# A change to a kernel

A Trainium2 kernel in raw Bass. Each change is traced through the code before it is run; then its result is given, and at the end why.

## The inputs

From the reference program:

~~~python
kernel_name = 'mk_macaron_d2_jaxref_r8_58c84e'
~~~

The reference program's inputs, by name, type and shape:

~~~text
L0_attn_x: float32 [32, 256, 128]
L0_attn_W_qkv: float32 [384, 128]
L0_attn_b_qkv: float32 [384]
L0_ffn_router_w: float32 [128, 8]
L0_ffn_w1: float32 [8, 128, 512]
L0_ffn_b1: float32 [8, 512]
L0_ffn_w2: float32 [8, 512, 128]
L0_ffn_b2: float32 [8, 128]
L0_ffn_gamma: float32 [8, 128]
L0_ffn_beta: float32 [8, 128]
L1_attn_w_q: float32 [128, 1024]
L1_attn_w_k: float32 [128, 1024]
L1_attn_w_v: float32 [128, 1024]
L1_attn_w_o: float32 [1024, 128]
L1_attn_rel_bias_table: float32 [32, 16]
L1_ffn_w_gate: float32 [352, 128]
L1_ffn_w_up: float32 [352, 128]
L1_ffn_w_down: float32 [128, 352]
~~~

## The kernel

This version passes the check below. Parts that the changes do not touch are left out, as marked.

~~~python
from contextlib import ExitStack
import numpy as np
import concourse.bass as bass
import concourse.mybir as mybir
F32 = mybir.dt.float32
F16 = mybir.dt.float16
I32 = mybir.dt.int32
U32 = mybir.dt.uint32
ALU = mybir.AluOpType
ACT = mybir.ActivationFunctionType
AX = mybir.AxisListType
P = 128
D = 128
SEQ = 256
BATCH = 32
TOKENS = BATCH * SEQ
TILES = TOKENS // P
GT = 4
GROUPS = TILES // GT
GN = GT * P
SEQ_TILES = SEQ // P
# ... lines 22 to 25 left out
class Memory:
    def __init__(self, nc, stack, prefix, clears=True):
        self.nc, self.stack, self.prefix = nc, stack, prefix
        self.sems = []
        if clears:
            stack.callback(self.clear)
# ... lines 32 to 35 left out
                def _(sp):
                    for sem in self.sems:
                        sp.sem_clear(sem)
    def sb(self, name, shape, dtype=F32):
        return self.stack.enter_context(self.nc.sbuf_tensor(self.prefix + name, shape, dtype))
    def ps(self, name, shape, dtype=F32):
        return self.stack.enter_context(self.nc.psum_tensor(self.prefix + name, shape, dtype))
    def sem(self, name):
        self.sems.append(self.stack.enter_context(self.nc.semaphore(self.prefix + name)))
        return self.sems[-1]
class Chain:
    def __init__(self, eng, sem):
        self.eng, self.sem, self.n = eng, sem, 0
# ... lines 49 to 51 left out
    def link(self, ins):
        self.n += 1
        ins.then_inc(self.sem, 1)
        self.eng.wait_ge(self.sem, self.n)
# ... lines 56 to 64 left out
    for _ in range(NEWTON_STEPS):
        newton_step(v, chain, y, var, t)
class LayerNorm:
    def __init__(self, mem, rows, eps):
        self.rows, self.eps = rows, eps
        self.stats = mem.sb("ln_stats", [P, rows, 6])
        self.mv = mem.sb("ln_mean_var", [P, rows, 2])
        self.var = mem.sb("ln_var", [P, rows])
        self.tmp = mem.sb("ln_tmp", [P, rows])
        self.rstd = mem.sb("ln_rstd", [P, rows])
    PARTS = 2 + NEWTON_STEPS
    def statistics(self, v, chain, x, first_part=0):
# ... lines 77 to 95 left out
    def normalise(self, v, z, x):
        for r in range(self.rows):
            ins = v.tensor_scalar(z(r), x(r), self.mv[:, r, 0:1], self.rstd[:, r:r + 1], ALU.subtract, ALU.mult)
        return ins
def loop_groups(eng, first, last, body):
    if last > first:
        with eng.Fori(first, last) as i:
            body(i)
def there(i, n):
    return not isinstance(i, int) or 0 <= i + n < GROUPS
# ... lines 106 to 111 left out
def decay_attention(nc, name, x_res, ident, wqkv_dram, bqk_dram, bv_dram, decay_dram, combine):
    with ExitStack() as stack:
# ... lines 114 to 123 left out
        sT = m.sb("sT", [P, GROUP_SEQS, 3 * P])
# ... lines 125 to 131 stand in the diff
        v_ps = m.ps("v_ps", [P, GT, D])
        s_ps = [m.ps(f"s_ps{b}", [P, 512]) for b in range(GROUP_SEQS)]
        o_ps = m.ps("o_ps", [P, GT, D])
        loaded = m.sem("loaded")
        link = m.sem("link")
# ... lines 137 to 144 left out
        block = stack.enter_context(nc.Block())
        @block.sync
        def _(sp):
            sp.dma_start(wqkv[:], wqkv_dram).then_inc(loaded, 16)
# ... lines 149 to 154 stand in the diff
            def statistics(i):
                if combine:
# ... lines 157 to 221 left out
        def _(pe):
# ... lines 223 to 263 left out
            pe.wait_ge(loaded, 64)
            turn(0)
# ... lines 266 to 275 stand in the diff
TOP_K = 2
EXPERT_Z_SCALE = 2.0 ** 8
W1_SCALE = 2.0 ** 6
# ... lines 279 to 294 stand in the diff
        w = {key: m.sb(key, shape, dtype) for key, shape, dtype in (
# ... lines 296 to 300 left out
            ("gamma", [P, EXPERTS, D], F32),
            ("beta", [P, EXPERTS, D], F32),
# ... lines 303 to 312 stand in the diff
        w1 = m.sb("w1", [P, EXPERTS, CHUNKS, P])
        router = m.sb("router", [P, EXPERTS])
        expert_ids = m.sb("expert_ids", [P, EXPERTS])
        region_start = m.sb("region_start", [P, EXPERTS])
        block_ids = m.sb("block_ids", [1, BLOCKS])
# ... lines 318 to 325 stand in the diff
        top_at = m.sb("top_at", [P, STEP, 8], U32)
        top_id = m.sb("top_id", [P, STEP, TOP_K])
        spread = m.sb("spread", [P, TILES])
        tanh = m.sb("tanh", [P, TILES])
        hot = m.sb("hot", [P, TILES, TOP_K, EXPERTS])
# ... lines 331 to 334 left out
        row = m.sb("row", [P, TILES, TOP_K])
        target = [m.sb(f"target{b}", [P, STEP, TOP_K], U32) for b in range(2)]
        tail = m.sb("tail", [1, EXPERTS], I32)
        ln = LayerNorm(m, STEP, 1e-5)
        shift = m.sb("shift", [P, STEP])
        count = m.sb("count", [P, EXPERTS])
# ... lines 341 to 353 stand in the diff
        n_ps = m.ps("n_ps", [P, EXPERTS])
        loaded, link = m.sem("loaded"), m.sem("link")
        stats_ready, z_ready, z_turned, zT_ready = m.sem("stats_ready"), m.sem("z_ready"), m.sem("z_turned"), m.sem("zT_ready")
        logits_done, both_ready, counted = m.sem("logits_done"), m.sem("both_ready"), m.sem("counted")
# ... lines 358 to 367 stand in the diff
                behind_first()
            loop_groups(eng, 1, STEPS // 2 - 1, pair)
            pair(STEPS // 2 - 1)
        def behind(j, s, n):
            return not isinstance(j, int) or 0 <= 2 * j + s + n < STEPS
        @block.sync
        def _(sp):
            sp.dma_start(router[:], a["router"]).then_inc(loaded, 16)
            sp.dma_start(expert_ids[:], a["expert_ids"].partition_broadcast(P)).then_inc(loaded, 16)
# ... lines 377 to 382 stand in the diff
            for key in ("b2", "gamma", "beta"):
                sp.dma_start(w[key][:], a[key].partition_broadcast(P)).then_inc(weights_loaded, 16)
            sp.wait_ge(weights_loaded, 16 * 6)
# ... lines 386 to 394 stand in the diff
            def statistics(i, first):
# ... lines 396 to 400 left out
            def choose(j, s):
                i = j * 2 + s
                tiles = bass.ds(i * STEP, STEP)
# ... lines 404 to 423 left out
                chain.link(ins)
# ... lines 425 to 431 stand in the diff
                    if behind(j, s, 1):
                        statistics(j * 2 + s + 1, False)
                    choose(j, s)
            def keep_low_w1():
                for e in range(EXPERTS):
                    v.wait_ge(w1_ready, 2 * e + 1)
                    v.scalar_tensor_tensor(w["w1_low"][:, e, :, :], w1[:, e, :, :], W1_SCALE, w["w1_high"][:, e, :, :],
                                           ALU.mult, ALU.subtract).then_inc(w1_ready, 1)
            def tables():
                chain.link(v.tensor_tensor(count[:], taken[:], region_start[:], ALU.subtract))
                chain.link(v.tensor_scalar(count_int[:], count[:], float(BLOCK_ROWS - 1), None, ALU.add))
                chain.link(v.tensor_scalar(count_int[:], count_int[:], BLOCK_ROWS.bit_length() - 1, None, ALU.logical_shift_right))
# ... lines 444 to 473 stand in the diff
            v.tensor_copy(tail[:], taken[0:1, :]).then_inc(tail_ready, 1)
            tables()
            v.wait_ge(tanh_ready, 1)
            v.tensor_scalar(w["gate"][:, 0, :], tanh[:], -0.25, 0.25, ALU.mult, ALU.add)
            chain.link(v.tensor_scalar(w["gate"][:, 1, :], tanh[:], 0.25, 0.25, ALU.mult, ALU.add))
        @block.scalar
        def _(act):
            def normalise(j, s):
                i = j * 2 + s
                act.wait_ge(stats_ready, i + 1)
# ... lines 484 to 492 stand in the diff
                    act.activation(zT[:, half * GN:(half + 1) * GN], t_ps[half][:], ACT.Copy).then_inc(zT_ready, 1)
            def pair(j):
# ... lines 495 to 500 stand in the diff
                for e in range(EXPERTS):
                    if e > 0:
                        act.wait_ge(w1_ready, 2 * e)
                    act.activation(w["w1_high"][:, e, :, :], w1[:, e, :, :], ACT.Copy, scale=W1_SCALE).then_inc(w1_ready, 1)
# ... lines 505 to 508 left out
        def _(pe):
            def turn_and_route(j, s):
                i = j * 2 + s
# ... lines 512 to 518 stand in the diff
                    for r in range(half * GT, (half + 1) * GT):
# ... lines 520 to 530 left out
            def pair(j):
                for s in range(2):
                    turn_and_route(j, s)
                    count_before(j * 2 + s)
# ... lines 535 to 538 left out
        def _(pool):
            def pair(j):
# ... lines 541 to 563 stand in the diff
        t_ps = [m.ps(f"t_ps{b}", [P, BLOCK_ROWS]) for b in range(SET)]
        h_ps = [m.ps(f"h_ps{b}", [P, 2, BLOCK_ROWS]) for b in range(CHUNKS // 2)]
# ... lines 566 to 579 stand in the diff
            loop_groups(eng, first, SETS // 2 - 1, pair)
            pair(SETS // 2 - 1)
        def behind(j, s, n):
            return not isinstance(j, int) or 0 <= 2 * j + s + n < SETS
        def first_set(n):
            return isinstance(n, int) and n == 0
        def expert(eng, n, b):
# ... lines 587 to 606 stand in the diff
                    if behind(j, s, 2):
                        sp.wait_ge(z_turned, n * SET + SET)
                        sp.sem_inc(carried, 1)
# ... lines 610 to 624 stand in the diff
                pe.wait_ge(z_loaded[s], nth * SET_LOADS + SET_LOADS)
# ... lines 626 to 632 stand in the diff
                pe.wait_ge(low_ready, n * SET + (b + 1))
                for half in range(HALVES):
                    if not (first_set(n) and b == 0):
                        pe.wait_ge(h_ready, (n * SET + b) * HALVES + (half + 1 - HALVES))
# ... lines 637 to 672 left out
        def _(act):
# ... lines 674 to 687 left out
            def pair(j):
# ... lines 689 to 703 left out
        def _(v):
# ... lines 705 to 709 left out
            def residual(n, s):
                v.wait_ge(o_done, n + 1)
# ... lines 712 to 722 stand in the diff
            def pair(j):
                chain.restart()
                for s in range(2):
# ... lines 726 to 729 left out
                    if behind(j, s, 2):
# ... lines 731 to 737 stand in the diff
                for b in range(SET):
                    keep_low(n, b)
# ... lines 740 to 822 stand in the diff
# ... lines 823 to 831 left out
PAIR = 2
class Fp4:
    def __init__(self, mem, name, width):
        self.width, self.blocks = width, width // FP4_BLOCK
        self.peak = mem.sb(name + "_peak", [P, self.blocks])
        self.scale = mem.sb(name + "_scale", [P, self.blocks])
        self.inverse = mem.sb(name + "_inverse", [P, self.blocks])
        self.ratio = mem.sb(name + "_ratio", [P, width])
        self.power = mem.sb(name + "_power", [P, width])
        self.steps = mem.sb(name + "_steps", [P, width])
# ... lines 842 to 874 left out
        self.scale = mem.sb(name + "_scale", [P, self.blocks])
# ... lines 876 to 906 left out
    def __init__(self, m, w_up_gate, w_down, ident, a):
        self.w_up_gate, self.w_down, self.ident, self.a = w_up_gate, w_down, ident, a
        self.rows = m.sb("rows", [P, self.HALVES + INNER])
        self.quant = Fp4(m, "w", self.HALVES + INNER)
        self.t_ps = [m.ps(f"w_ps{n}", [P, CHUNK_COUNT * P]) for n in range(3)]
        self.loaded, self.zeroed, self.quantised = m.sem("w_loaded"), m.sem("w_zeroed"), m.sem("w_quantised")
        self.turned, self.kept = m.sem("w_turned"), m.sem("w_kept")
    def load(self, sp):
        sp.wait_ge(self.zeroed, 1)
        for n, w in enumerate((self.a["w_gate"], self.a["w_up"])):
            for c, (at, rows_here) in enumerate(INNER_CHUNKS):
                col = (n * CHUNK_COUNT + c) * P
                sp.dma_start(self.rows[0:rows_here, col:col + P], w[at:at + rows_here, :]).then_inc(self.loaded, 16)
        sp.dma_start(self.rows[:, self.HALVES:self.HALVES + INNER], self.a["w_down"]).then_inc(self.loaded, 16)
# ... lines 921 to 935 left out
        for c, (at, size) in enumerate(INNER_CHUNKS):
# ... lines 937 to 943 left out
        for c, (_, size) in enumerate(INNER_CHUNKS):
# ... lines 945 to 965 left out
        link, pad_ready, stats_ready = m.sem("link"), m.sem("pad_ready"), m.sem("stats_ready")
# ... lines 967 to 972 left out
        stored, carried = m.sem("stored"), m.sem("carried")
        block = stack.enter_context(nc.Block())
# ... lines 975 to 979 left out
            def store(i):
                sp.wait_ge(o_free, i + 2)
                sp.sem_inc(carried, 1)
                sp.dma_start(out_dram[:, bass.ds(i * GT, GT), :], x_res[:, bass.ds(i * GT, GT), :]).then_inc(stored, 16)
# ... lines 984 to 1204 left out
D_HEAD = 64
BUCKETS = 32
MAX_DISTANCE = 128
HUGE = float(np.finfo(np.float32).max)
QUAD = 4
QUADS = HEADS // QUAD
PROBS = 4
# ... lines 1212 to 1230 left out
        self.loaded, self.picked, self.kept = m.sem("table_loaded"), m.sem("picked"), m.sem("vec_kept")
        self.written, self.skewed, self.bias_ready = m.sem("vec_written"), m.sem("skewed"), m.sem("bias_ready")
    def load(self, sp):
        sp.dma_start(self.table[:], self.a["bias_table"]).then_inc(self.loaded, 16)
        sp.dma_start(self.bucket_of[:], self.a["bucket_of"]).then_inc(self.loaded, 16)
# ... lines 1236 to 1253 left out
def combine_and_prepare(nc, name, x_res, ident, bias, w_up_gate, w_down, norms, combine, a):
    with ExitStack() as stack:
        m = Memory(nc, stack, name)
        weights = Fp4Weights(m, w_up_gate, w_down, ident, a)
# ... lines 1258 to 1270 stand in the diff
            weights.turn(pe)
        @block.scalar
        def _(act):
# ... lines 1274 to 1299 stand in the diff
        wqT = m.sb("wqT", [P, HEADS // 2, D])
# ... lines 1301 to 1321 left out
        t_ps = [m.ps(f"t_ps{b}", [P, SEQ_TILES, SEQ]) for b in range(2)]
# ... lines 1323 to 1325 left out
        loaded, link = m.sem("loaded"), m.sem("link")
# ... lines 1327 to 1336 left out
        block = stack.enter_context(nc.Block())
# ... lines 1338 to 1487 left out
            def normalise(i):
                for r in range(GT):
                    t = bass.ds(i * GT + r, 1)
                    ins = act.activation(z[:, r:r + 1, :], x_res[:, t, :], ACT.Identity, bias=shift[:, t], scale=norms.rstd[:, t])
                ins.then_inc(z_ready, 1)
# ... lines 1493 to 1569 left out
            def normalise(i, k):
                pool.wait_ge(inverse_ready, i * GROUP_UNITS + (k + 1))
                pool.tensor_tensor(prob[k % PROBS][:], prob[k % PROBS][:],
                                   inverse[k % PROBS][:].unsqueeze(2).to_broadcast([P, SEQ_TILES, SEQ]), ALU.mult)\
                    .then_inc(prob_ready, 1)
# ... lines 1575 to 1702 left out
def build(nc, a, out):
    x_dram = a["x"].rearrange("(t p) d -> p t d", p=P)
    out_dram = out.rearrange("(t p) d -> p t d", p=P)
    per = TILES // STREAM_PARTS
    with ExitStack() as stack:
        m = Memory(nc, stack, "top_", clears=False)
        x_res = m.sb("x_res", [P, TILES, D])
        ident = m.sb("ident", [P, P])
        stream_in = m.sem("stream_in")
        with nc.Block() as block:
            @block.sync
            def _(sp):
                for n in range(STREAM_PARTS):
                    sp.dma_start(x_res[:, n * per:(n + 1) * per, :], x_dram[:, n * per:(n + 1) * per, :]).then_inc(stream_in, 16)
                sp.dma_start(ident[:], a["ident"]).then_inc(stream_in, 16)
                sp.wait_ge(stream_in, 16 * (STREAM_PARTS + 1))
        w_up_gate = m.sb("w_up_gate", [P, 2 * INNER])
        w_down = m.sb("w_down", [P, CHUNK_COUNT, P])
# ... lines 1721 to 1728 stand in the diff
                decay_attention(nc, f"p{n}_", x_res, ident, a["wqkv"], a["bqk"], a["bv"], a["decay"], combine)
# ... lines 1730 to 1740 left out
            combine = left if phase[0] == "M" else None
def shape_constants():
# ... lines 1743 to 1748 left out
    half, exact = BUCKETS // 2, BUCKETS // 4
    far = np.maximum(np.abs(distance), 1).astype(np.float32) / np.float32(exact)
# ... lines 1751 to 1760 stand in the diff
        return np.ascontiguousarray(a)
# ... lines 1762 to 1794 left out
~~~

## The check

Each version is built for the chip and then run in the instruction-level simulator with its race detector on. The run must end, and the outputs must be finite and agree with the reference within bounds. A version can fail by a data race, a semaphore race, a deadlock, NaN or inf, wrong values, a read of memory that it has not written, or a refusal by the build. The simulator fills memory that was never written with NaN and refuses most reads of bytes that still belong to an earlier tile. The race detector takes semaphore waits and drains, with what follows from them, as order. Queue order serves between TensorE's matmuls and transposes, except in the row-tile case below; on another engine it does not order a compute instruction's write after an earlier compute instruction's read, whatever the distance. It also counts as data races, when nothing orders them, two engines on one PSUM bank and 32-partition quadrant, reads included; two matmuls from different row tiles of one tiling mode into one bank and quadrant; and two Pool instructions in which different Q7 cores both read or both write the same 16 partitions, the cores being counted from each operand's start partition. A wait on an engine's compute instruction covers its earlier compute instructions. Most reads of SBUF or PSUM bytes last written under another tensor's name are refused, padding included.

## Change 1, to the kernel above

~~~diff
--- before.py
+++ after.py
@@ -125,7 +125,7 @@
         ln = LayerNorm(m, GT, 1e-5)
         shift = m.sb("shift", [P, GT])
         if combine:
-            combine.allocate(m)
+            combine.allocate(m, GROUPS)
         z_ps = m.ps("z_ps", [P, GN])
         q_ps = m.ps("q_ps", [P, GN])
         k_ps = m.ps("k_ps", [P, GN])
@@ -149,6 +149,8 @@
             sp.dma_start(bqk[:], bqk_dram).then_inc(loaded, 16)
             sp.dma_start(bv[:], bv_dram.partition_broadcast(P)).then_inc(loaded, 16)
             sp.dma_start(decay[:], decay_dram).then_inc(loaded, 16)
+            if combine:
+                combine.load_all(sp)
         @block.vector
         def _(v):
             chain = Chain(v, link)
@@ -266,10 +268,6 @@
             project(0)
             turn(1)
             loop_and_peel(pe, 0, 3, body)
-        @block.gpsimd
-        def _(pool):
-            if combine:
-                combine.gather_all(pool)
 EXPERTS = 8
 D_FF = 512
 CHUNKS = D_FF // P
@@ -279,16 +277,21 @@
 BLOCK_TILES = 2
 BLOCK_ROWS = BLOCK_TILES * P
 REGION = TOKENS + BLOCK_ROWS
+ROW = D + 1
 STEP = 8
 STEPS = TILES // STEP
 SET = 2
 SET_TILES = SET * BLOCK_TILES
 SETS = -(-(TOKENS * TOP_K // BLOCK_ROWS + EXPERTS - 1) // (2 * SET)) * 2
 BLOCKS = SETS * SET
+EMPTY_BLOCKS = BLOCKS - TOKENS * TOP_K // BLOCK_ROWS
+EMPTY_START = EXPERTS * REGION
+SPARE_TILES = (EXPERTS + EMPTY_BLOCKS) * BLOCK_TILES
 SCATTERS = 16 * STEP * TOP_K
+SLOTS = 4
 def sparse_buffers(nc):
-    return (nc.dram_tensor("rows_by_expert", (EXPERTS * REGION, D), F32, kind="Internal").ap(),
-            nc.dram_tensor("results_by_block", (BLOCKS * BLOCK_ROWS, D), F32, kind="Internal").ap())
+    return (nc.dram_tensor("rows_by_expert", (EMPTY_START + EMPTY_BLOCKS * BLOCK_ROWS, ROW), F32, kind="Internal").ap(),
+            nc.dram_tensor("results_by_token", (TOP_K * TOKENS + SPARE_TILES * P, D), F32, kind="Internal").ap())
 def moe(nc, name, x_res, ident, a, dram_rows, dram_results, routes, top):
     with ExitStack() as stack:
         m = Memory(nc, stack, name)
@@ -303,10 +306,10 @@
             ("expert_of", [1, BLOCKS], I32),
             ("row_of", [1, BLOCKS], I32))}
         w.update(routes)
-        scattered, gathered = ([top.sem(f"{name}{key}{b}") for b in range(2)] for key in ("scattered", "gathered"))
+        scattered, returned = ([top.sem(f"{name}{key}{b}") for b in range(2)] for key in ("scattered", "returned"))
         route_tokens(nc, name + "r_", x_res, ident, a, w, dram_rows, scattered)
-        run_experts(nc, name + "e_", ident, w, dram_rows, dram_results)
-        return Combine(x_res, routes, dram_results, gathered)
+        run_experts(nc, name + "e_", ident, w, dram_rows, dram_results, returned)
+        return Combine(x_res, routes, dram_results)
 def route_tokens(nc, name, x_res, ident, a, w, dram_rows, scattered):
     with ExitStack() as stack:
         m = Memory(nc, stack, name)
@@ -318,8 +321,10 @@
         before_f32 = m.sb("before_f32", [P, P])
         before = m.sb("before", [P, P], F16)
         ones = m.sb("ones", [P, P], F16)
-        zeros = m.sb("zeros", [P, BLOCK_TILES, D])
-        z = [m.sb(f"z{b}", [P, STEP, D]) for b in range(2)]
+        zeros = m.sb("zeros", [P, SPARE_TILES, ROW])
+        slots_f32 = m.sb("slots_f32", [P, TILES * TOP_K + SPARE_TILES])
+        slots = m.sb("slots", [P, TILES * TOP_K + SPARE_TILES], U32)
+        z = [m.sb(f"z{b}", [P, STEP, TOP_K, ROW]) for b in range(2)]
         zT = m.sb("zT", [P, STEP * P])
         logits = m.sb("logits", [P, STEP, EXPERTS])
         top = m.sb("top", [P, STEP, 8])
@@ -341,13 +346,11 @@
         count_int = m.sb("count_int", [P, EXPERTS], I32)
         blocks = m.sb("blocks", [P, EXPERTS])
         first_block = m.sb("first_block", [P, EXPERTS + 1])
-        offset = m.sb("offset", [P, EXPERTS])
-        rise = m.sb("rise", [P, EXPERTS])
-        block_id = m.sb("block_id", [1, BLOCKS])
-        reached = m.sb("reached", [1, BLOCKS, EXPERTS])
+        offset = m.sb("offset", [P, EXPERTS + 1])
+        rise = m.sb("rise", [P, EXPERTS + 1])
+        reached = m.sb("reached", [1, BLOCKS, EXPERTS + 1])
         of_block = m.sb("of_block", [1, 2, BLOCKS])
-        all_picked = m.sb("all_picked", [P, TILES * TOP_K, EXPERTS])
-        back = m.sb("back", [P, TILES * TOP_K])
+        slot_of = slots[:, 0:TILES * TOP_K].rearrange("p (t k) -> p t k", k=TOP_K)
         t_ps = [m.ps(f"t_ps{b}", [P, GN]) for b in range(2)]
         r_ps = m.ps("r_ps", [P, STEP, EXPERTS])
         f_ps = m.ps("f_ps", [P, STEP, EXPERTS])
@@ -358,10 +361,10 @@
         target_ready, tail_ready = m.sem("target_ready"), m.sem("tail_ready")
         spread_ready, tanh_ready, w1_ready, padded = m.sem("spread_ready"), m.sem("tanh_ready"), m.sem("w1_ready"), m.sem("padded")
         carried = m.sem("carried")
-        before_ready = m.sem("before_ready")
+        before_ready, z_doubled = m.sem("before_ready"), m.sem("z_doubled")
         weights_loaded = m.sem("weights_loaded")
         block = stack.enter_context(nc.Block())
-        FIRST_LOADS = 16 * 5
+        FIRST_LOADS = 16 * 6
         def step_pairs(eng, pair, behind_first=None):
             pair(0)
             if behind_first:
@@ -377,6 +380,7 @@
             sp.dma_start(region_start[:], a["region_start"].partition_broadcast(P)).then_inc(loaded, 16)
             sp.dma_start(before_f32[:], a["before"]).then_inc(loaded, 16)
             sp.dma_start(block_ids[:], a["block_ids"]).then_inc(loaded, 16)
+            sp.dma_start(slots_f32[:], a["slots"]).then_inc(loaded, 16)
             sp.dma_start(w1[:], a["w1"]).then_inc(weights_loaded, 16)
             sp.dma_start(w["w2"][:], a["w2"]).then_inc(weights_loaded, 16)
             sp.dma_start(w["b1"][:], a["b1"]).then_inc(weights_loaded, 16)
@@ -386,9 +390,11 @@
             sp.wait_ge(tail_ready, 1)
             for e in range(EXPERTS):
                 at = sp.value_load(tail[0:1, e:e + 1], min_val=0, max_val=EXPERTS * REGION - BLOCK_ROWS)
-                sp.dma_start(dram_rows[bass.ds(at, BLOCK_ROWS), :].rearrange("(t p) d -> p t d", p=P), zeros[:])\
-                    .then_inc(padded, 16)
-            sp.wait_ge(padded, 16 * EXPERTS)
+                sp.dma_start(dram_rows[bass.ds(at, BLOCK_ROWS), :].rearrange("(t p) d -> p t d", p=P),
+                             zeros[:, e * BLOCK_TILES:(e + 1) * BLOCK_TILES, :]).then_inc(padded, 16)
+            sp.dma_start(dram_rows[EMPTY_START:EMPTY_START + EMPTY_BLOCKS * BLOCK_ROWS, :].rearrange("(t p) d -> p t d", p=P),
+                         zeros[:, EXPERTS * BLOCK_TILES:SPARE_TILES, :]).then_inc(padded, 16)
+            sp.wait_ge(padded, 16 * (EXPERTS + 1))
         @block.vector
         def _(v):
             chain = Chain(v, link)
@@ -425,7 +431,8 @@
                 chain.link(v.tensor_reduce(row[:, tiles, :], picked[:], AX.X, ALU.add))
                 if behind(j, s, -2):
                     v.wait_ge(scattered[s], j * SCATTERS)
-                v.tensor_scalar(target[s][:], row[:, tiles, :], 0.0, None, ALU.add).then_inc(target_ready, 1)
+                v.tensor_scalar(target[s][:], row[:, tiles, :], 0.0, None, ALU.add)
+                v.tensor_copy(z[s][:, :, :, D:ROW].bitcast(U32), slot_of[:, tiles, :].unsqueeze(3)).then_inc(target_ready, 1)
             def pair(j):
                 chain.restart()
                 for s in range(2):
@@ -444,30 +451,27 @@
                 chain.link(v.tensor_copy(blocks[:], count_int[:]))
                 for e in range(EXPERTS):
                     chain.link(v.tensor_tensor(first_block[:, e + 1:e + 2], first_block[:, e:e + 1], blocks[:, e:e + 1], ALU.add))
-                chain.link(v.scalar_tensor_tensor(offset[:], first_block[:, 0:EXPERTS], -float(BLOCK_ROWS), region_start[:], ALU.mult, ALU.add))
+                v.memset(offset[:, EXPERTS:EXPERTS + 1], float(EMPTY_START - (BLOCKS - EMPTY_BLOCKS) * BLOCK_ROWS))
+                chain.link(v.scalar_tensor_tensor(offset[:, 0:EXPERTS], first_block[:, 0:EXPERTS], -float(BLOCK_ROWS), region_start[:],
+                                                  ALU.mult, ALU.add))
                 v.tensor_copy(rise[:, 0:1], offset[:, 0:1])
-                chain.link(v.tensor_tensor(rise[:, 1:EXPERTS], offset[:, 1:EXPERTS], offset[:, 0:EXPERTS - 1], ALU.subtract))
-                chain.link(v.tensor_scalar(first_block[:, EXPERTS:EXPERTS + 1], first_block[:, EXPERTS:EXPERTS + 1], -1.0, None, ALU.add))
-                chain.link(v.tensor_scalar(block_id[:], block_ids[:], first_block[0:1, EXPERTS:EXPERTS + 1], None, ALU.min))
-                chain.link(v.tensor_tensor(reached[:], block_id[:].unsqueeze(2).to_broadcast([1, BLOCKS, EXPERTS]),
-                                           first_block[0:1, 0:EXPERTS].unsqueeze(1).to_broadcast([1, BLOCKS, EXPERTS]), ALU.is_ge))
+                chain.link(v.tensor_tensor(rise[:, 1:EXPERTS + 1], offset[:, 1:EXPERTS + 1], offset[:, 0:EXPERTS], ALU.subtract))
+                chain.link(v.tensor_tensor(reached[:], block_ids[:].unsqueeze(2).to_broadcast([1, BLOCKS, EXPERTS + 1]),
+                                           first_block[0:1, :].unsqueeze(1).to_broadcast([1, BLOCKS, EXPERTS + 1]), ALU.is_ge))
                 chain.link(v.tensor_reduce(of_block[:, 0, :], reached[:], AX.X, ALU.add))
-                chain.link(v.tensor_scalar(w["expert_of"][:], of_block[:, 0, :], -1.0, None, ALU.add))
-                chain.link(v.tensor_tensor(reached[:], reached[:], rise[0:1, :].unsqueeze(1).to_broadcast([1, BLOCKS, EXPERTS]),
+                chain.link(v.tensor_scalar(w["expert_of"][:], of_block[:, 0, :], -1.0, float(EXPERTS - 1), ALU.add, ALU.min))
+                chain.link(v.tensor_tensor(reached[:], reached[:], rise[0:1, :].unsqueeze(1).to_broadcast([1, BLOCKS, EXPERTS + 1]),
                                            ALU.mult))
                 chain.link(v.tensor_reduce(of_block[:, 1, :], reached[:], AX.X, ALU.add))
-                chain.link(v.scalar_tensor_tensor(w["row_of"][:], block_id[:], float(BLOCK_ROWS), of_block[:, 1, :], ALU.mult, ALU.add))
-                chain.link(v.tensor_tensor(all_picked[:], hot[:].rearrange("p t k e -> p (t k) e"),
-                                           offset[:].unsqueeze(1).to_broadcast([P, TILES * TOP_K, EXPERTS]), ALU.mult))
-                flat = lambda ap: ap.rearrange("p t k -> p (t k)")
-                chain.link(v.tensor_reduce(back[:], all_picked[:], AX.X, ALU.add))
-                chain.link(v.tensor_tensor(flat(w["result_of"][:]), flat(row[:]), back[:], ALU.subtract))
+                chain.link(v.scalar_tensor_tensor(w["row_of"][:], block_ids[:], float(BLOCK_ROWS), of_block[:, 1, :], ALU.mult, ALU.add))
             chain.restart()
             v.memset(ones[:], 1.0)
             v.memset(zeros[:], 0.0)
             chain.link(v.memset(first_block[:], 0.0))
             statistics(0, True)
             v.wait_ge(loaded, FIRST_LOADS)
+            chain.link(v.tensor_copy(slots[:], slots_f32[:]))
+            v.tensor_copy(zeros[:, :, D:ROW].bitcast(U32), slots[:, TILES * TOP_K:TILES * TOP_K + SPARE_TILES].unsqueeze(2))
             v.tensor_copy(before[:], before_f32[:]).then_inc(before_ready, 1)
             chain.link(v.tensor_copy(taken[:], region_start[:]))
             step_pairs(v, pair, keep_low_w1)
@@ -484,9 +488,11 @@
                 if behind(j, s, -2):
                     act.wait_ge(scattered[s], j * SCATTERS)
                 for r in range(STEP):
-                    ins = act.activation(z[s][:, r:r + 1, :], x_res[:, bass.ds(i * STEP + r, 1), :], ACT.Identity,
+                    ins = act.activation(z[s][:, r:r + 1, 0, 0:D], x_res[:, bass.ds(i * STEP + r, 1), :], ACT.Identity,
                                          bias=shift[:, r:r + 1], scale=ln.rstd[:, r:r + 1])
                 ins.then_inc(z_ready, 1)
+            def second_copy(s):
+                act.activation(z[s][:, :, 1, 0:D], z[s][:, :, 0, 0:D], ACT.Copy).then_inc(z_doubled, 1)
             def turned(i):
                 for half in range(2):
                     act.wait_ge(z_turned, i * 2 + (half + 1))
@@ -495,6 +501,7 @@
                 for s in range(2):
                     normalise(j, s)
                     turned(j * 2 + s)
+                    second_copy(s)
             act.preload_act_table_set("gelu_and_others")
             def keep_high_w1():
                 act.wait_ge(weights_loaded, 16 * 6)
@@ -512,7 +519,7 @@
                 pe.wait_ge(z_ready, i + 1)
                 for half in range(2):
                     for r in range(GT):
-                        ins = pe.transpose(t_ps[half][:, r * P:(r + 1) * P], z[s][:, half * GT + r, :], ident[:])
+                        ins = pe.transpose(t_ps[half][:, r * P:(r + 1) * P], z[s][:, half * GT + r, 0, 0:D], ident[:])
                     ins.then_inc(z_turned, 1)
                 for half in range(2):
                     pe.wait_ge(zT_ready, i * 2 + (half + 1))
@@ -541,23 +548,25 @@
                 for s in range(2):
                     pool.wait_ge(target_ready, j * 2 + (s + 1))
                     pool.sem_inc(carried, 1)
+                    pool.wait_ge(z_doubled, j * 2 + (s + 1))
+                    pool.sem_inc(carried, 1)
                     for r in range(STEP):
                         for k in range(TOP_K):
                             pool.indirect_dma_start(dram_rows, bass.IndirectOffsetOnAxis(ap=target[s][:, r, k:k + 1], axis=0),
-                                                    z[s][:, r, :], None).then_inc(scattered[s], 16)
+                                                    z[s][:, r, k, :], None).then_inc(scattered[s], 16)
             step_pairs(pool, pair)
             pool.wait_ge(scattered[0], STEPS // 2 * SCATTERS)
             pool.wait_ge(scattered[1], STEPS // 2 * SCATTERS)
-def run_experts(nc, name, ident, w, dram_rows, dram_results):
+def run_experts(nc, name, ident, w, dram_rows, dram_results, returned):
     with ExitStack() as stack:
         m = Memory(nc, stack, name)
-        z = [m.sb(f"z{b}", [P, SET_TILES, D]) for b in range(2)]
+        z = [m.sb(f"z{b}", [P, SET_TILES, ROW]) for b in range(2)]
+        slot = [m.sb(f"slot{b}", [P, SET_TILES], U32) for b in range(SLOTS)]
         zT_high = m.sb("zT_high", [P, SET, BLOCK_ROWS], F16)
         zT_low = m.sb("zT_low", [P, SET, BLOCK_ROWS], F16)
         hT = m.sb("hT", [P, SET, CHUNKS, BLOCK_ROWS])
         z_b2 = [m.sb(f"z_b2{b}", [P, SET_TILES, D]) for b in range(2)]
         res = m.sb("res", [P, SET_TILES, D])
-        normed = [m.sb(f"normed{b}", [P, SET_TILES, D]) for b in range(2)]
         scaled = m.sb("scaled", [P, SET_TILES, D])
         result = [m.sb(f"result{b}", [P, SET_TILES, D]) for b in range(2)]
         ln = LayerNorm(m, SET_TILES, 1e-6)
@@ -566,14 +575,13 @@
         o_ps = [m.ps(f"o_ps{b}", [P, SET_TILES, D]) for b in range(2)]
         link, z_turned, high_ready, low_ready = m.sem("link"), m.sem("z_turned"), m.sem("high_ready"), m.sem("low_ready")
         z_loaded = [m.sem(f"z_loaded{b}") for b in range(2)]
-        stored = [m.sem(f"stored{b}") for b in range(2)]
         h_done, h_ready, o_done, o_free = m.sem("h_done"), m.sem("h_ready"), m.sem("o_done"), m.sem("o_free")
-        zb_ready, n_ready, result_ready = m.sem("zb_ready"), m.sem("n_ready"), m.sem("result_ready")
-        scaled_ready = m.sem("scaled_ready")
-        carried = m.sem("carried")
+        zb_ready, result_ready = m.sem("zb_ready"), m.sem("result_ready")
+        carried, slot_ready = m.sem("carried"), m.sem("slot_ready")
         block = stack.enter_context(nc.Block())
         HALVES = CHUNKS // 2
         SET_LOADS = 16 * SET
+        SET_RETURNS = 16 * SET_TILES
         def set_pairs(eng, pair, first=1):
             for j in range(first):
                 pair(j)
@@ -587,20 +595,17 @@
             return eng.value_load(w["expert_of"][0:1, bass.ds(n * SET + b, 1)], min_val=0, max_val=EXPERTS - 1)
         def of_expert(name, e):
             return w[name][:, bass.ds(e, 1), :].to_broadcast([P, BLOCK_TILES, D])
+        def tile_of(name, e):
+            return w[name][:, bass.ds(e, 1), :].rearrange("p e d -> p (e d)")
         def tiles(b):
             return slice(b * BLOCK_TILES, (b + 1) * BLOCK_TILES)
         @block.sync
         def _(sp):
             def load(n, s):
                 for b in range(SET):
-                    at = sp.value_load(w["row_of"][0:1, bass.ds(n * SET + b, 1)], min_val=0, max_val=EXPERTS * REGION - BLOCK_ROWS)
+                    at = sp.value_load(w["row_of"][0:1, bass.ds(n * SET + b, 1)], min_val=0, max_val=EMPTY_START + EMPTY_BLOCKS * BLOCK_ROWS - BLOCK_ROWS)
                     sp.dma_start(z[s][:, tiles(b), :], dram_rows[bass.ds(at, BLOCK_ROWS), :].rearrange("(t p) d -> p t d", p=P))\
                         .then_inc(z_loaded[s], 16)
-            def store(n, s):
-                sp.wait_ge(result_ready, n + 1)
-                sp.sem_inc(carried, 1)
-                rows = dram_results[bass.ds(n * (SET * BLOCK_ROWS), SET * BLOCK_ROWS), :].rearrange("(t p) d -> p t d", p=P)
-                sp.dma_start(rows, result[s][:]).then_inc(stored[s], 16)
             def pair(j):
                 for s in range(2):
                     n = j * 2 + s
@@ -610,15 +615,9 @@
                         sp.wait_ge(zb_ready, n + 1)
                         sp.sem_inc(carried, 1)
                         load(n + 2, s)
-                    if behind(j, s, -3):
-                        store(n - 3, 1 - s)
             load(0, 0)
             load(1, 1)
             set_pairs(sp, pair, 2)
-            for n in range(SETS - 3, SETS):
-                store(n, n % 2)
-            for s in range(2):
-                sp.wait_ge(stored[s], 16 * SETS // 2)
         @block.tensor
         def _(pe):
             def turn(n, s, b, nth):
@@ -626,7 +625,7 @@
                 if not first_set(n):
                     pe.wait_ge(low_ready, n * SET + (b + 1 - SET))
                 for t in range(BLOCK_TILES):
-                    ins = pe.transpose(t_ps[b][:, t * P:(t + 1) * P], z[s][:, b * BLOCK_TILES + t, :], ident[:])
+                    ins = pe.transpose(t_ps[b][:, t * P:(t + 1) * P], z[s][:, b * BLOCK_TILES + t, 0:D], ident[:])
                 ins.then_inc(z_turned, 1)
             def up(n, b):
                 e = expert(pe, n, b)
@@ -712,11 +711,18 @@
                 v.wait_ge(zb_ready, n + 1)
                 v.tensor_tensor(res[:], o_ps[s][:], z_b2[s][:], ALU.add).then_inc(o_free, 1)
                 v.wait_ge(o_free, n + 1)
-            def normalise(n, s):
+            def normalise(n, s, nth):
+                es = [expert(v, n, b) for b in range(SET)]
+                for r in range(SET_TILES):
+                    ins = v.scalar_tensor_tensor(scaled[:, r, :], res[:, r, :], ln.mv[:, r, 0:1],
+                                                 tile_of("gamma", es[r // BLOCK_TILES]), ALU.subtract, ALU.mult)
+                chain.link(ins)
                 if not (isinstance(n, int) and n < 2):
-                    v.wait_ge(scaled_ready, n - 1)
-                ln.normalise(v, lambda r: normed[s][:, r, :], lambda r: res[:, r, :]).then_inc(n_ready, 1)
-                v.wait_ge(n_ready, n + 1)
+                    v.wait_ge(returned[s], nth * SET_RETURNS)
+                for r in range(SET_TILES):
+                    ins = v.scalar_tensor_tensor(result[s][:, r, :], scaled[:, r, :], ln.rstd[:, r:r + 1],
+                                                 tile_of("beta", es[r // BLOCK_TILES]), ALU.mult, ALU.add)
+                ins.then_inc(result_ready, 1)
             def statistics(first, last):
                 for part in range(first, last):
                     ln.statistics_part(v, chain, lambda r: res[:, r, :], part)
@@ -731,7 +737,7 @@
                         keep_low(n + 2, 0)
                     if behind(j, s, -1):
                         statistics(2, ln.PARTS)
-                        normalise(n - 1, 1 - s)
+                        normalise(n - 1, 1 - s, j + s - 1)
                     if behind(j, s, 2):
                         keep_low(n + 2, 1)
             for n in range(2):
@@ -740,83 +746,83 @@
             set_pairs(v, pair)
             residual(SETS - 1, 1)
             statistics(0, ln.PARTS)
-            normalise(SETS - 1, 1)
+            normalise(SETS - 1, 1, SETS // 2 - 1)
         @block.gpsimd
         def _(pool):
-            def z_plus_b2(n, s, nth):
+            def take(n, q, nth):
+                s = q % 2
                 es = [expert(pool, n, b) for b in range(SET)]
                 pool.wait_ge(z_loaded[s], nth * SET_LOADS + SET_LOADS)
+                pool.sem_inc(carried, 1)
+                if not (isinstance(n, int) and n < SLOTS):
+                    pool.wait_ge(returned[s], (nth - 1) * SET_RETURNS)
+                    pool.sem_inc(carried, 1)
+                pool.tensor_copy(slot[q][:], z[s][:, :, D:ROW].bitcast(U32).rearrange("p t o -> p (t o)")).then_inc(slot_ready, 1)
                 if not (isinstance(n, int) and n < 2):
                     pool.wait_ge(o_free, n - 1)
+                    pool.sem_inc(carried, 1)
+                for b, e in enumerate(es):
+                    ins = pool.tensor_tensor(z_b2[s][:, tiles(b), :], z[s][:, tiles(b), 0:D], of_expert("b2", e), ALU.add)
+                ins.then_inc(zb_ready, 1)
+            def give_back(n, q):
+                s = q % 2
+                pool.wait_ge(result_ready, n + 1)
                 pool.sem_inc(carried, 1)
-                for b, e in enumerate(es):
-                    ins = pool.tensor_tensor(z_b2[s][:, tiles(b), :], z[s][:, tiles(b), :], of_expert("b2", e), ALU.add)
-                ins.then_inc(zb_ready, 1)
-            def scale(n, s, nth):
-                es = [expert(pool, n, b) for b in range(SET)]
-                pool.wait_ge(n_ready, n + 1)
-                if not first_set(n):
-                    pool.wait_ge(result_ready, n)
+                pool.wait_ge(slot_ready, n + 1)
                 pool.sem_inc(carried, 1)
-                for b, e in enumerate(es):
-                    ins = pool.tensor_tensor(scaled[:, tiles(b), :], normed[s][:, tiles(b), :], of_expert("gamma", e), ALU.mult)
-                ins.then_inc(scaled_ready, 1)
-                pool.wait_ge(scaled_ready, n + 1)
-                if not (isinstance(n, int) and n < 2):
-                    pool.wait_ge(stored[s], nth * 16)
-                pool.sem_inc(carried, 1)
-                for b, e in enumerate(es):
-                    ins = pool.tensor_tensor(result[s][:, tiles(b), :], scaled[:, tiles(b), :], of_expert("beta", e), ALU.add)
-                ins.then_inc(result_ready, 1)
-            def pair(j):
-                for s in range(2):
-                    n = j * 2 + s
-                    if behind(j, s, 1):
-                        z_plus_b2(n + 1, 1 - s, j + s)
-                    if behind(j, s, -1):
-                        scale(n - 1, 1 - s, j + s - 1)
-            z_plus_b2(0, 0, 0)
-            set_pairs(pool, pair)
-            scale(SETS - 1, 1, SETS // 2 - 1)
+                for t in range(SET_TILES):
+                    pool.indirect_dma_start(dram_results, bass.IndirectOffsetOnAxis(ap=slot[q][:, t:t + 1], axis=0),
+                                            result[s][:, t, :], None).then_inc(returned[s], 16)
+            def four(j):
+                for q in range(SLOTS):
+                    n = j * SLOTS + q
+                    if not isinstance(n, int) or n + 1 < SETS:
+                        take(n + 1, (q + 1) % SLOTS, j * (SLOTS // 2) + (q + 1) // 2)
+                    if not isinstance(n, int) or n > 0:
+                        give_back(n - 1, (q - 1) % SLOTS)
+            take(0, 0, 0)
+            four(0)
+            loop_groups(pool, 1, SETS // SLOTS - 1, four)
+            four(SETS // SLOTS - 1)
+            give_back(SETS - 1, SLOTS - 1)
+            for s in range(2):
+                pool.wait_ge(returned[s], SETS // 2 * SET_RETURNS)
 class Combine:
-    HALF = GT // 2
-    GATHERS = 16 * HALF * TOP_K
-    def __init__(self, x_res, routes, dram_results, gathered):
-        self.x_res, self.gate, self.result_of = x_res, routes["gate"], routes["result_of"]
-        self.dram_results, self.gathered = dram_results, gathered
-    def allocate(self, m):
-        self.source = [m.sb(f"source{h}", [P, self.HALF, TOP_K], U32) for h in range(2)]
-        self.got = [m.sb(f"got{h}", [P, self.HALF, TOP_K, D]) for h in range(2)]
-        self.source_ready, self.added_one, self.added = ([m.sem(f"{key}{h}") for h in range(2)]
-                                                         for key in ("source_ready", "added_one", "added"))
+    def __init__(self, x_res, routes, dram_results):
+        self.x_res, self.gate = x_res, routes["gate"]
+        self.results = dram_results[0:TOP_K * TOKENS, :].rearrange("(k t p) d -> p t k d", p=P, k=TOP_K)
+    def allocate(self, m, groups):
+        self.groups = groups
+        self.got = m.sb("got", [P, groups * GT, TOP_K, D])
+        self.landed = [m.sem(f"landed{r}") for r in range(GT)]
+        self.added_one, self.added = m.sem("added_one"), m.sem("added")
         self.carried = m.sem("carried")
-    def gather(self, pool, i, halves=(0, 1)):
-        for h in halves:
-            if there(i, -1):
-                pool.wait_ge(self.added[h], i)
-                pool.sem_inc(self.carried, 1)
-            rows = self.result_of[:, bass.ds(i * GT + h * self.HALF, self.HALF), :]
-            pool.tensor_copy(self.source[h][:], rows).then_inc(self.source_ready[h], 1)
-            pool.wait_ge(self.source_ready[h], i + 1)
-            pool.sem_inc(self.carried, 1)
-            for r in range(self.HALF):
-                for k in range(TOP_K):
-                    pool.indirect_dma_start(self.got[h][:, r, k, :], None, self.dram_results,
-                                            bass.IndirectOffsetOnAxis(ap=self.source[h][:, r, k:k + 1], axis=0))\
-                        .then_inc(self.gathered[h], 16)
-    def gather_all(self, pool):
-        self.gather(pool, 0)
-        loop_groups(pool, 1, GROUPS, lambda i: self.gather(pool, i))
-    def add(self, v, i):
-        for h in range(2):
-            v.wait_ge(self.gathered[h], i * self.GATHERS + self.GATHERS)
-            for k, done in enumerate((self.added_one[h], self.added[h])):
-                for r in range(self.HALF):
-                    t = bass.ds(i * GT + h * self.HALF + r, 1)
-                    x = self.x_res[:, t, :].rearrange("p t d -> p (t d)")
-                    ins = v.scalar_tensor_tensor(x, self.got[h][:, r, k, :], self.gate[:, k, t], x, ALU.mult, ALU.add)
-                ins.then_inc(done, 1)
-                v.wait_ge(done, i + 1)
+    def load(self, sp, i, first):
+        for r in range(GT):
+            if not (isinstance(i, int) and i == 0):
+                sp.wait_ge(self.landed[r], i * (16 * TOP_K))
+                sp.sem_inc(self.carried, 1)
+            if r == 0 and first > 0:
+                sp.wait_ge(self.added, i - (first - 1))
+                sp.sem_inc(self.carried, 1)
+            at = bass.ds((i - first) * GT + r, 1)
+            for k in range(TOP_K):
+                sp.dma_start(self.got[:, at, k, :], self.results[:, bass.ds(i * GT + r, 1), k, :]).then_inc(self.landed[r], 16)
+    def load_all(self, sp):
+        self.load(sp, 0, 0)
+        loop_groups(sp, 1, self.groups, lambda i: self.load(sp, i, 0))
+        loop_groups(sp, self.groups, GROUPS, lambda i: self.load(sp, i, self.groups))
+    def add(self, v, i, first=0):
+        for k, done in enumerate((self.added_one, self.added)):
+            for r in range(GT):
+                if k == 0:
+                    v.wait_ge(self.landed[r], i * (16 * TOP_K) + 16 * TOP_K)
+                t = bass.ds(i * GT + r, 1)
+                x = self.x_res[:, t, :].rearrange("p t d -> p (t d)")
+                got = self.got[:, bass.ds((i - first) * GT + r, 1), k, :].rearrange("p t d -> p (t d)")
+                ins = v.scalar_tensor_tensor(x, got, self.gate[:, k, t], x, ALU.mult, ALU.add)
+            ins.then_inc(done, 1)
+            v.wait_ge(done, i + 1)
         v.sem_inc(self.carried, 1)
 FP4_BLOCK = 16
 INNER = 352
@@ -1258,13 +1264,15 @@
         position = PositionBias(nc, m, bias, a)
         link = m.sem("link")
         if combine:
-            combine.allocate(m)
+            combine.allocate(m, GROUPS // 2)
         block = stack.enter_context(nc.Block())
         @block.sync
         def _(sp):
             position.load(sp)
             weights.load(sp)
             position.skew(sp)
+            if combine:
+                combine.load_all(sp)
         @block.tensor
         def _(pe):
             position.pick(pe)
@@ -1274,26 +1282,20 @@
             position.keep(act)
             position.turn_round(act)
             weights.keep(act)
-        @block.gpsimd
-        def _(pool):
-            if combine:
-                combine.gather_all(pool)
         @block.vector
         def _(v):
             chain = Chain(v, link)
-            def complete(i):
-                combine.add(v, i)
+            def complete(i, first=0):
+                combine.add(v, i, first)
                 norms.raw(v, i * GT, GT, x_res)
-            def complete_groups(first, last):
-                loop_groups(v, first, last, complete)
             weights.zero(v)
             chain.restart()
             if combine:
                 complete(0)
-                complete_groups(1, GROUPS // 2)
+                loop_groups(v, 1, GROUPS // 2, complete)
             weights.quantise(v, chain)
             if combine:
-                complete_groups(GROUPS // 2, GROUPS)
+                loop_groups(v, GROUPS // 2, GROUPS, lambda i: complete(i, GROUPS // 2))
 def bias_attention(nc, name, x_res, ident, bias, norms, a):
     with ExitStack() as stack:
         m = Memory(nc, stack, name)
@@ -1721,8 +1723,7 @@
         bias = m.sb("bias", [P, SEQ_TILES, HEADS, SEQ])
         norms = LayerNorm(m, TILES, 1e-5)
         dram_rows, dram_results = sparse_buffers(nc)
-        routes = {"gate": m.sb("gate", [P, TOP_K, TILES]),
-                  "result_of": m.sb("result_of", [P, TILES, TOP_K], U32)}
+        routes = {"gate": m.sb("gate", [P, TOP_K, TILES])}
         combine, raw_there = None, False
         for n, phase in enumerate(PHASES):
             if phase[0] == "A" and phase[1] == "0":
@@ -1751,10 +1752,14 @@
     by_log = exact + (np.log(far) / np.float32(np.log(MAX_DISTANCE / exact)) * np.float32(half - exact)).astype(np.int32)
     bucket = np.where(np.abs(distance) < exact, np.abs(distance), np.minimum(by_log, half - 1)) + half * (distance > 0)
     bucket_of = (np.arange(BUCKETS)[:, None] == bucket[None, :]).astype(np.float32)
+    row = np.arange(P)[:, None, None]
+    token_slots = np.arange(TOP_K)[None, None, :] * TOKENS + np.arange(TILES)[None, :, None] * P + row
+    spare_slots = TOP_K * TOKENS + np.arange(SPARE_TILES)[None, :] * P + np.arange(P)[:, None]
     return {"bucket_of": bucket_of, "ident": np.eye(P, dtype=np.float32), "decay": decay.astype(np.float32),
             "expert_ids": np.arange(EXPERTS, dtype=np.float32),
             "region_start": np.arange(EXPERTS, dtype=np.float32) * REGION,
             "block_ids": np.arange(BLOCKS, dtype=np.float32)[None, :],
+            "slots": np.concatenate([token_slots.reshape(P, TILES * TOP_K), spare_slots], axis=1).astype(np.float32),
             "before": np.triu(np.ones((P, P), np.float32), 1)}
 def layouts(w):
     def c(a):
~~~

### Trace

1. Hunks in order.
- decay_attention: `combine.allocate(m, GROUPS)`; loads move to the sync engine; the Pool gather goes.
- Constants: `ROW` = 129, `EMPTY_BLOCKS`, `SPARE_TILES`, `SLOTS`; larger DRAM buffers.
- moe: `returned` replaces `gathered`.
- route_tokens: `zeros`, `slots`, doubled `z`, 9-wide `offset`/`rise`/`reached`, `FIRST_LOADS` = 96, an empty-block pad DMA, a slot copy into `z`, rewritten `tables`, `second_copy` with `z_doubled`.
- run_experts: 129-wide `z`, `slot[4]`; stores, `normed` and Pool `scale` removed; Vector `normalise` does gamma and beta; Pool `take` and `give_back`.
- Combine: plain loads, `got`, `landed`. combine_and_prepare: half-size `got`. build: `result_of` gone; `slots` constant.

2. Constants. 8192 tokens, 64 tiles, 64 full blocks. SETS = ceil(71/4)*2 = 36, BLOCKS = 72, EMPTY_BLOCKS = 8, SPARE_TILES = 32. SETS/SLOTS = 9 is whole. EMPTY_START = 67584. `dram_results` has 16384 + 4096 = 20480 rows; `slots` has 128 + 32 columns, highest value 20479, exact in fp32.

3. Do the tables send each block to written rows? Used blocks u lie in 64..71. Offset[8] = 67584 - 64*256, so block 64 reads row 67584 and block 71 reads 67584 + 1792, which equals the `max_val`. The extra pad DMA writes those 2048 rows. `expert_of` is clamped to 7. For block b below u the rises up to its expert sum to offset[e]; empty experts only add equal comparisons. The memset of offset[8] precedes a linked instruction, so that wait covers it. Rows past each tail come from the 256-row pads. Correct.

4. Are slot numbers unique and placed right? Token slot = k*8192 + t*128 + p, and `results` views "(k t p) d", the same. Pads use tiles 2e and 2e+1, the empty blocks tiles 16..31. No row is read by two blocks, so no index repeats in a scatter. The VectorE copy of `slots_f32` into `slots` goes through fp32, exact below 2^24 as the Trainium skill's VectorE page states.

5. Initial order in route_tokens. `v.memset(zeros[:], 0.0)` is followed by the linked memset of `first_block`; that wait covers zeros. The `slots` copy is linked before zeros column D is written. Sync loads before that wait: router, expert_ids, region_start, before, block_ids, slots: 6*16 = 96. Sync reads zeros after `tail_ready`, incremented later on Vector. Final pad count 9*16. Closed.

6. Does `second_copy` read `z` before ScalarE has written it? normalise raises `z_ready`; PE waits on it, transposes and raises `z_turned`; `turned` waits on both halves; then the copy runs. The order is transitive. Reuse: at j=1 normalise waits `scattered[s]` >= 256. Those scatters follow Pool's `z_doubled` wait, so the previous second_copy read is ordered before the rewrite. The same holds at the last pair. The Vector slot write follows `v.wait_ge(scattered[s], j * SCATTERS)`, and `target_ready` on the later instruction covers `target`. ScalarE writes 0:D only, Vector column D only, so bytes are disjoint.

7. run_experts, Vector. Formula: (res - mean)*gamma, then *rstd + beta: the LayerNorm regrouped. `scaled` is linked before use. Is `scaled` overwritten while the previous set's second step reads it? `residual` comes between, and `v.wait_ge(o_free, n + 1)` waits on a later Vector instruction, covering those reads. `nth`: set 2j-1 gives j-1, set 2j gives j, set 35 gives 17. For set 2 the wait is `returned[0]` >= 64, exactly set 0's four scatters. Set 35 waits for 17*64, sets 1..33. Closed.

8. run_experts, Pool. take(0), then q=0: take(1); q=1: take(2), give_back(0); q=2: take(3), give_back(1); q=3: take(4,0,2), waiting `returned[0]` >= 64, already issued at q=1. Middle, j=4, q=3: take(20,0,10) waits 9*64 on returned[0], sets 0..16 even; slot 0 was last used by set 16. Last: n=35 takes nothing, then give_back(34) and give_back(35); final waits 18*64 each. Two sets of one parity are never in flight together, since result n+2 waits for set n's returns; the shared-semaphore warning on the DMA page is met.

9. Can the engines wait in a ring? take(n+1) needs residual n-1. Before it Vector has normalise(n-2), needing returns of set n-4, given at an earlier Pool step. The middle of Vector's pair is left out; the tail calls show residual, statistics, normalise in that order. give_back(n-1) follows with normalise(n-1), needing set n-3's returns, given at step n-2. No ring shows.

10. Sync reloads `z[s]` after `z_turned` and `zb_ready` n+1; `zb_ready` is on the Pool add after the slot copy, so both reads are covered. Removing stores removes the waits on `stored`, replaced by `returned`. PE's slice becomes `0:D`, keeping slot bits out of the transpose.

11. Operand legality. `z[s][:, :, D:ROW].bitcast(U32).rearrange("p t o -> p (t o)")` joins stride 129 with a size-1 dimension; this is the one unusual view, addressable as a single stride. Whether the builder accepts it is not settled by a printed line. Pool uses SBUF only. `tile_of` joins contiguous dimensions, and the `got` view joins a size-1 dimension with a contiguous one.

12. Combine. Each group adds 32 to `landed[r]`; load i waits i*32, so one group per semaphore is in flight, and add waits i*32+32. In the half-size form load 8 waits `added` >= 1 before refilling group 0; load 15 waits >= 8 for group 7. Vector raises `added` after both k steps. The earlier block waited for all returns before the loads read DRAM.

13. Does sync deadlock in combine_and_prepare? weights.load waits `zeroed`, raised by Vector before complete(0). position.skew is fed by TensorE and ScalarE in the printed order; its body is left out. Vector's quantise needs only loads issued earlier on sync.

14. Space. route_tokens grows by about 15.1 KiB (zeros) + 8.1 (z) + 1.3, less about 4.5: near 20 KiB. Decay `got` is 64 KiB beside the 32 KiB `x_res`; half-size `got` is 32 KiB. Full totals rest on left-out lines; the visible parts stay well under 208 KiB.

15. Weighing: no fault met. The riskiest access is the rewrite of `result[s]` while its scatter reads it, closed by `v.wait_ge(returned[s], nth * SET_RETURNS)`. Residual doubt lies with the size-1 rearrange and unseen space. A pass is expected.

Verdict before the run: it passes the check (chance of passing: 83 in 100).

### Result

The version passed the check. It also gave the right result on a Trainium2 chip.

## Why change 1 passed

A near version failed with a data race:

~~~text
RaceCondition: Single-core race (core 0)
WRITE(results_by_token) without proper synchronization with prior op WRITE(results_by_token) that updates p0_e_returned1 to 1072, but this WRITE only waited on p0_e_returned1 >= 1024. Both are SDMA packets (numbered per (queue, engine) ring, over the whole run, in the order their producers registered them): prior is packet #262 on SWDGE queue 0 (qPoolDynamic) engine 0; current is packet #264 on SWDGE queue 0 (qPoolDynamic) engine 0: same ring (engine 0), but no packet from #262 up to (not including) #264 carries DMB or WB, and a bit on the later packet itself orders nothing before it. Remedy:  [cut]
[cut]
~~~

From that version to this one (the hunks that bear on the fault; 3 others are left out):

~~~diff
--- before.py
+++ after.py
@@ -285,9 +285,12 @@
 SETS = -(-(TOKENS * TOP_K // BLOCK_ROWS + EXPERTS - 1) // (2 * SET)) * 2
 BLOCKS = SETS * SET
+EMPTY_BLOCKS = BLOCKS - TOKENS * TOP_K // BLOCK_ROWS
+EMPTY_START = EXPERTS * REGION
+SPARE_TILES = (EXPERTS + EMPTY_BLOCKS) * BLOCK_TILES
 SCATTERS = 16 * STEP * TOP_K
 SLOTS = 4
 def sparse_buffers(nc):
-    return (nc.dram_tensor("rows_by_expert", (EXPERTS * REGION, ROW), F32, kind="Internal").ap(),
-            nc.dram_tensor("results_by_token", (TOP_K * TOKENS + BLOCK_ROWS, D), F32, kind="Internal").ap())
+    return (nc.dram_tensor("rows_by_expert", (EMPTY_START + EMPTY_BLOCKS * BLOCK_ROWS, ROW), F32, kind="Internal").ap(),
+            nc.dram_tensor("results_by_token", (TOP_K * TOKENS + SPARE_TILES * P, D), F32, kind="Internal").ap())
 def moe(nc, name, x_res, ident, a, dram_rows, dram_results, routes, top):
     with ExitStack() as stack:
@@ -319,7 +322,7 @@
         before = m.sb("before", [P, P], F16)
         ones = m.sb("ones", [P, P], F16)
-        zeros = m.sb("zeros", [P, BLOCK_TILES, ROW])
-        slots_f32 = m.sb("slots_f32", [P, TILES * TOP_K + BLOCK_TILES])
-        slots = m.sb("slots", [P, TILES * TOP_K + BLOCK_TILES], U32)
+        zeros = m.sb("zeros", [P, SPARE_TILES, ROW])
+        slots_f32 = m.sb("slots_f32", [P, TILES * TOP_K + SPARE_TILES])
+        slots = m.sb("slots", [P, TILES * TOP_K + SPARE_TILES], U32)
         z = [m.sb(f"z{b}", [P, STEP, TOP_K, ROW]) for b in range(2)]
         zT = m.sb("zT", [P, STEP * P])
@@ -344,8 +347,7 @@
         blocks = m.sb("blocks", [P, EXPERTS])
         first_block = m.sb("first_block", [P, EXPERTS + 1])
-        offset = m.sb("offset", [P, EXPERTS])
-        rise = m.sb("rise", [P, EXPERTS])
-        block_id = m.sb("block_id", [1, BLOCKS])
-        reached = m.sb("reached", [1, BLOCKS, EXPERTS])
+        offset = m.sb("offset", [P, EXPERTS + 1])
+        rise = m.sb("rise", [P, EXPERTS + 1])
+        reached = m.sb("reached", [1, BLOCKS, EXPERTS + 1])
         of_block = m.sb("of_block", [1, 2, BLOCKS])
         slot_of = slots[:, 0:TILES * TOP_K].rearrange("p (t k) -> p t k", k=TOP_K)
@@ -389,7 +391,9 @@
             for e in range(EXPERTS):
                 at = sp.value_load(tail[0:1, e:e + 1], min_val=0, max_val=EXPERTS * REGION - BLOCK_ROWS)
-                sp.dma_start(dram_rows[bass.ds(at, BLOCK_ROWS), :].rearrange("(t p) d -> p t d", p=P), zeros[:])\
-                    .then_inc(padded, 16)
-            sp.wait_ge(padded, 16 * EXPERTS)
+                sp.dma_start(dram_rows[bass.ds(at, BLOCK_ROWS), :].rearrange("(t p) d -> p t d", p=P),
+                             zeros[:, e * BLOCK_TILES:(e + 1) * BLOCK_TILES, :]).then_inc(padded, 16)
+            sp.dma_start(dram_rows[EMPTY_START:EMPTY_START + EMPTY_BLOCKS * BLOCK_ROWS, :].rearrange("(t p) d -> p t d", p=P),
+                         zeros[:, EXPERTS * BLOCK_TILES:SPARE_TILES, :]).then_inc(padded, 16)
+            sp.wait_ge(padded, 16 * (EXPERTS + 1))
         @block.vector
         def _(v):
@@ -448,17 +452,17 @@
                 for e in range(EXPERTS):
                     chain.link(v.tensor_tensor(first_block[:, e + 1:e + 2], first_block[:, e:e + 1], blocks[:, e:e + 1], ALU.add))
-                chain.link(v.scalar_tensor_tensor(offset[:], first_block[:, 0:EXPERTS], -float(BLOCK_ROWS), region_start[:], ALU.mult, ALU.add))
+                v.memset(offset[:, EXPERTS:EXPERTS + 1], float(EMPTY_START - (BLOCKS - EMPTY_BLOCKS) * BLOCK_ROWS))
+                chain.link(v.scalar_tensor_tensor(offset[:, 0:EXPERTS], first_block[:, 0:EXPERTS], -float(BLOCK_ROWS), region_start[:],
+                                                  ALU.mult, ALU.add))
                 v.tensor_copy(rise[:, 0:1], offset[:, 0:1])
-                chain.link(v.tensor_tensor(rise[:, 1:EXPERTS], offset[:, 1:EXPERTS], offset[:, 0:EXPERTS - 1], ALU.subtract))
-                chain.link(v.tensor_scalar(first_block[:, EXPERTS:EXPERTS + 1], first_block[:, EXPERTS:EXPERTS + 1], -1.0, None, ALU.add))
-                chain.link(v.tensor_scalar(block_id[:], block_ids[:], first_block[0:1, EXPERTS:EXPERTS + 1], None, ALU.min))
-                chain.link(v.tensor_tensor(reached[:], block_id[:].unsqueeze(2).to_broadcast([1, BLOCKS, EXPERTS]),
-                                           first_block[0:1, 0:EXPERTS].unsqueeze(1).to_broadcast([1, BLOCKS, EXPERTS]), ALU.is_ge))
+                chain.link(v.tensor_tensor(rise[:, 1:EXPERTS + 1], offset[:, 1:EXPERTS + 1], offset[:, 0:EXPERTS], ALU.subtract))
+                chain.link(v.tensor_tensor(reached[:], block_ids[:].unsqueeze(2).to_broadcast([1, BLOCKS, EXPERTS + 1]),
+                                           first_block[0:1, :].unsqueeze(1).to_broadcast([1, BLOCKS, EXPERTS + 1]), ALU.is_ge))
                 chain.link(v.tensor_reduce(of_block[:, 0, :], reached[:], AX.X, ALU.add))
-                chain.link(v.tensor_scalar(w["expert_of"][:], of_block[:, 0, :], -1.0, None, ALU.add))
-                chain.link(v.tensor_tensor(reached[:], reached[:], rise[0:1, :].unsqueeze(1).to_broadcast([1, BLOCKS, EXPERTS]),
+                chain.link(v.tensor_scalar(w["expert_of"][:], of_block[:, 0, :], -1.0, float(EXPERTS - 1), ALU.add, ALU.min))
+                chain.link(v.tensor_tensor(reached[:], reached[:], rise[0:1, :].unsqueeze(1).to_broadcast([1, BLOCKS, EXPERTS + 1]),
                                            ALU.mult))
                 chain.link(v.tensor_reduce(of_block[:, 1, :], reached[:], AX.X, ALU.add))
-                chain.link(v.scalar_tensor_tensor(w["row_of"][:], block_id[:], float(BLOCK_ROWS), of_block[:, 1, :], ALU.mult, ALU.add))
+                chain.link(v.scalar_tensor_tensor(w["row_of"][:], block_ids[:], float(BLOCK_ROWS), of_block[:, 1, :], ALU.mult, ALU.add))
             chain.restart()
             v.memset(ones[:], 1.0)
@@ -468,5 +472,5 @@
             v.wait_ge(loaded, FIRST_LOADS)
             chain.link(v.tensor_copy(slots[:], slots_f32[:]))
-            v.tensor_copy(zeros[:, :, D:ROW].bitcast(U32), slots[:, TILES * TOP_K:TILES * TOP_K + BLOCK_TILES].unsqueeze(2))
+            v.tensor_copy(zeros[:, :, D:ROW].bitcast(U32), slots[:, TILES * TOP_K:TILES * TOP_K + SPARE_TILES].unsqueeze(2))
             v.tensor_copy(before[:], before_f32[:]).then_inc(before_ready, 1)
             chain.link(v.tensor_copy(taken[:], region_start[:]))
@@ -601,5 +604,5 @@
             def load(n, s):
                 for b in range(SET):
-                    at = sp.value_load(w["row_of"][0:1, bass.ds(n * SET + b, 1)], min_val=0, max_val=EXPERTS * REGION - BLOCK_ROWS)
+                    at = sp.value_load(w["row_of"][0:1, bass.ds(n * SET + b, 1)], min_val=0, max_val=EMPTY_START + EMPTY_BLOCKS * BLOCK_ROWS - BLOCK_ROWS)
                     sp.dma_start(z[s][:, tiles(b), :], dram_rows[bass.ds(at, BLOCK_ROWS), :].rearrange("(t p) d -> p t d", p=P))\
                         .then_inc(z_loaded[s], 16)
@@ -1752,5 +1755,5 @@
     row = np.arange(P)[:, None, None]
     token_slots = np.arange(TOP_K)[None, None, :] * TOKENS + np.arange(TILES)[None, :, None] * P + row
-    spare_slots = TOP_K * TOKENS + np.arange(BLOCK_TILES)[None, :] * P + np.arange(P)[:, None]
+    spare_slots = TOP_K * TOKENS + np.arange(SPARE_TILES)[None, :] * P + np.arange(P)[:, None]
     return {"bucket_of": bucket_of, "ident": np.eye(P, dtype=np.float32), "decay": decay.astype(np.float32),
             "expert_ids": np.arange(EXPERTS, dtype=np.float32),
~~~

The easiest place to break is the scatter into `results_by_token`. In `give_back` four scatters per set go out with no wait between them. `returned[s]` leaves neighbouring sets unordered: `v.wait_ge(returned[s], nth * SET_RETURNS)` waits for the earlier sets of the same parity, the last of them two sets back. Scatters of neighbouring sets must therefore hit different rows.

The near version broke this. It clamped extra blocks to the last used one (`block_id`, `ALU.min`), so those rows carried the same slots again. All experts' pads also shared the 256 rows after `TOP_K * TOKENS`.

In its message, 1072 is 1024 + 48, the third scatter of set 33, the first tile of block 67. The later write had waited only for 1024, as set 33 itself had. It is likely the first scatter of set 34, the first tile of block 68, a repeat of the same block. The message does not name the tiles.

Here `rise` has a ninth entry that sends blocks past the last used one to their own rows from `EMPTY_START` on. Each expert's pad and each empty block takes its own tiles of `zeros`, and `spare_slots` numbers all `SPARE_TILES` = 32 tiles. Every row read by a block holds its own slot, so no two scatters write the same row. The message and the Trainium skill's DMA page agree on the rule: one queue or engine does not order two DMA writes.

The trace in hindsight. The forecast was right. Steps 3 and 4 decided it: empty blocks read their own rows, and "No row is read by two blocks". Step 4 drew from this only that no index repeats in a scatter. The danger the near version's message shows lies between scatters of neighbouring sets, which share no wait. Step 15 named the rewrite of `result[s]` as the riskiest access instead. The result settles the size-1 `rearrange` of step 11 and the space doubt of step 14, since the build accepted both. It also bears out steps 9 and 13, which rested partly on left-out lines: the Vector pair's middle and the body of `position.skew`.

To carry over. When results are scattered to rows whose numbers travel with the data, check that padding and repeated blocks also carry unique numbers across every scatter that can be in flight, not just within one.
